# A change to a kernel

A Trainium2 kernel in Tile for eight cores. Each change is traced through the code before it is run; then its result is given, and at the end why.

## The inputs

From the reference program:

~~~python
kernel_name = 'mk_adj_resnorm_d1_adj_r2_eda5fe'
~~~

The reference program's inputs, by name, type and shape, before any split over the cores:

~~~text
x: bfloat16 [64, 128, 512]
adj: bfloat16 [64, 128, 128]
L0_gnn_n2e_q_w: bfloat16 [512, 512]
L0_gnn_n2e_q_b: bfloat16 [512]
L0_gnn_n2e_k_w: bfloat16 [512, 512]
L0_gnn_n2e_k_b: bfloat16 [512]
L0_gnn_n2e_v_w: bfloat16 [512, 512]
L0_gnn_n2e_v_b: bfloat16 [512]
L0_gnn_e2n_q_w: bfloat16 [512, 512]
L0_gnn_e2n_q_b: bfloat16 [512]
L0_gnn_e2n_k_w: bfloat16 [512, 512]
L0_gnn_e2n_k_b: bfloat16 [512]
L0_gnn_e2n_v_w: bfloat16 [512, 512]
L0_gnn_e2n_v_b: bfloat16 [512]
L0_gnn_norm1_g: bfloat16 [512]
L0_gnn_norm1_b: bfloat16 [512]
L0_gnn_norm2_g: bfloat16 [512]
L0_gnn_norm2_b: bfloat16 [512]
L0_gnn_norm3_g: bfloat16 [512]
L0_gnn_norm3_b: bfloat16 [512]
L0_gnn_ffn_w1: bfloat16 [2048, 512]
L0_gnn_ffn_b1: bfloat16 [2048]
L0_gnn_ffn_w2: bfloat16 [512, 2048]
L0_gnn_ffn_b2: bfloat16 [512]
~~~

## The kernel

This version passes the check below.

~~~python
from concourse import mybir
import concourse.bass as bass
import concourse.replica_groups as rg
from concourse.libnrt import PhysicalAddress
from concourse.masks import make_identity
BF = mybir.dt.bfloat16
F32 = mybir.dt.float32
ACT = mybir.ActivationFunctionType
OP = mybir.AluOpType
AX = mybir.AxisListType
ADD_MIN = None
NG = 8
P = 128
D = 512
H = 8
EPS = 1e-5
NEG = -1e30
def input_shard_spec():
    ax = ("core_a", "core_b", "hbm")
    return {"x": (ax, None, None), "adj": (ax, None, None)}
def kernel(tc, ins, outs):
    nc = tc.nc
    out = outs[0][:]
    W = {k[len("L0_gnn_"):]: v[:] for k, v in ins.items() if k.startswith("L0_gnn_")}
    x, adj = ins["x"][:], ins["adj"][:]
    import contextlib
    es = contextlib.ExitStack()
    with es:
        const = es.enter_context(tc.sbuf_pool(name="const", bufs=1))
        wp = es.enter_context(tc.sbuf_pool(name="wp", bufs=1))
        stg = es.enter_context(tc.sbuf_pool(name="stg", bufs=4))
        act = es.enter_context(tc.sbuf_pool(name="act", bufs=2))
        att = es.enter_context(tc.sbuf_pool(name="att", bufs=2))
        sml = es.enter_context(tc.sbuf_pool(name="sml", bufs=4))
        ps_s = es.enter_context(tc.psum_pool(name="ps_s", bufs=4))
        ps_t = es.enter_context(tc.psum_pool(name="ps_t", bufs=2))
        ps_m = es.enter_context(tc.psum_pool(name="ps_m", bufs=2))
        dram = es.enter_context(tc.tile_pool(name="dram", bufs=1, space=bass.MemoryType.DRAM))
        idb = const.tile([P, P], BF, name="idb")
        make_identity(nc, idb[:])
        mhalf = const.tile([P, 1], F32, name="mhalf")
        nc.gpsimd.memset(mhalf[:], -0.5)
        xn = const.tile([P, NG, D], BF, name="xn")
        xr = x.rearrange("g p f -> p g f")
        def load_w(ap, eng):
            t = stg.tile([P, 4, D], BF, name="wn", tag="wn")
            eng.dma_start(out=t[:], in_=ap)
            return t
        def wsrc(name):
            return W[name].rearrange("(c p) i -> p c i", p=P)
        rowsA = ["n2e_q_b", "n2e_k_b"]
        rowsB = ["e2n_q_b", "e2n_k_b", "norm1_g", "norm1_b", "norm2_g", "norm2_b", "ffn_b1"]
        NA, NR = 8, 4 * 6 + 16 + 8
        NB = NR - NA
        vrowA = const.tile([NA, P], BF, name="vrowA")
        vrowB = att.tile([P, 4, P], BF, name="vrowB", tag="bb", bufs=1)[0:NB, 0, :]
        col = {}
        def load_rows(names, t, r0, base, eng):
            for nme in names:
                n = W[nme].shape[0] // P
                eng.dma_start(out=t[r0 - base:r0 - base + n, :], in_=W[nme].rearrange("(c p) -> c p", p=P))
                col[nme] = r0
                r0 += n
        bc = {}
        def load_bc(nme):
            t = const.tile([P, D], BF, name="bc_" + nme)
            nc.sync.dma_start(out=t[:], in_=W[nme].unsqueeze(0).to_broadcast([P, D]))
            bc[nme] = t
        wn = {}
        nc.sync.dma_start(out=xn[:, 0:2, :], in_=xr[:, 0:2, :])
        wn["n2e_q_w"] = load_w(wsrc("n2e_q_w"), nc.scalar)
        load_rows(rowsA, vrowA, 0, 0, nc.sync)
        nc.sync.dma_start(out=xn[:, 2:4, :], in_=xr[:, 2:4, :])
        wn["n2e_k_w"] = load_w(wsrc("n2e_k_w"), nc.scalar)
        adn = const.tile([P, NG, P], BF, name="adn")
        nc.scalar.dma_start(out=adn[:], in_=adj.rearrange("g p f -> p g f"))
        load_rows(rowsB, vrowB, NA, NA, nc.gpsimd)
        wn["n2e_v_w"] = load_w(wsrc("n2e_v_w"), nc.sync)
        load_bc("n2e_v_b")
        nc.sync.dma_start(out=xn[:, 4:8, :], in_=xr[:, 4:8, :])
        wn["e2n_k_w"] = load_w(wsrc("e2n_k_w"), nc.sync)
        for nme in ["e2n_v_b", "norm2_g", "norm2_b", "ffn_b2", "norm3_g", "norm3_b"]:
            load_bc(nme)
        PE, DVE, SCA, POOL = (mybir.EngineType.PE, mybir.EngineType.DVE, mybir.EngineType.Activation, mybir.EngineType.Pool)
        evi = [0]
        def evac(dst, src):
            evi[0] += 1
            if evi[0] % 3 == 0:
                nc.scalar.activation(dst, src, ACT.Copy)
            else:
                nc.vector.tensor_copy(dst, src)
        vcol = const.tile([P, NR], F32, name="vcol")
        vcolb = const.tile([P, NR], BF, name="vcolb")
        def do_vcol(vrow, r0, n):
            pt = ps_t.tile([P, 8, P], BF, name="tp", tag="tp")
            nc.tensor.transpose(pt[:, 0, 0:n], vrow, idb[0:n, 0:n])
            nc.vector.tensor_copy(vcol[:, r0:r0 + n], pt[:, 0, 0:n])
            nc.vector.tensor_copy(vcolb[:, r0:r0 + n], pt[:, 0, 0:n])
        def vc(nme, c):
            k = col[nme] + c
            return vcol[:, k:k + 1]
        wT = {}
        for nme in ["n2e_q_w", "n2e_k_w", "n2e_v_w", "e2n_q_w", "e2n_k_w", "e2n_v_w"]:
            wT[nme] = wp.tile([P, 4, D], BF, name="T_" + nme)
        w1T = wp.tile([P, 4, 4 * D], BF, name="w1T")
        w2T = wp.tile([P, 16, D], BF, name="w2T")
        xT = [const.tile([P, 4, D], BF, name=f"xT{h}") for h in range(2)]
        mB = const.tile([P, NG, P], BF, name="mB")
        mBT = const.tile([P, NG, P], BF, name="mBT")
        r3 = const.tile([P, NG, D], BF, name="r3")
        k2b = const.tile([P, 4], F32, name="k2b")
        v2b = const.tile([P, D], F32, name="v2b")
        b1c = const.tile([P, 16], F32, name="b1c")
        cb2 = const.tile([P, D], BF, name="cb2")
        qT = [act.tile([P, 4, D], BF, name="qT", tag="qT") for h in range(2)]
        kT = [act.tile([P, 4, D], BF, name="kT", tag="kT") for h in range(2)]
        q2T = [act.tile([P, 4, D], BF, name="q2T", tag="q2T") for h in range(2)]
        k2T = [act.tile([P, 4, D], BF, name="k2T", tag="k2T") for h in range(2)]
        n1T = [act.tile([P, 4, D], BF, name="n1T", tag="n1T") for h in range(2)]
        n2T = [act.tile([P, 4, D], BF, name="n2T", tag="n2T") for h in range(2)]
        def tw_units(t, dst):
            def one(i2):
                pt = ps_t.tile([P, 2, 4, P], BF, name="tp", tag="tp")
                for k in range(2):
                    for oc in range(4):
                        ic = i2 * 2 + k
                        nc.tensor.transpose(pt[:, k, oc, :], t[:, oc, ic * P:(ic + 1) * P], idb[:])
                evac(dst[:, i2 * 2:i2 * 2 + 2, :], pt[:].rearrange("p k o f -> p k (o f)"))
            return [lambda i2=i2: one(i2) for i2 in range(2)]
        def xT_units(h):
            def one(g):
                pt = ps_t.tile([P, 4, 2, P], BF, name="tp", tag="tp")
                for k in range(2):
                    for c in range(4):
                        nc.tensor.transpose(pt[:, c, k, :], xn[:, h * 4 + g + k, c * P:(c + 1) * P], idb[:])
                evac(xT[h][:, :, g * P:(g + 2) * P], pt[:].rearrange("p c k f -> p c (k f)"))
            return [lambda g=g: one(g) for g in (0, 2)]
        def do_masks():
            nc.vector.tensor_scalar(out=mB[:], in0=adn[:], scalar1=0.0, scalar2=NEG, op0=OP.is_le, op1=OP.mult)
            pt = ps_t.tile([P, NG, P], BF, name="tp", tag="tp")
            for g in range(NG):
                nc.tensor.transpose(pt[:, g, :], mB[:, g, :], idb[:])
            nc.vector.tensor_copy(mBT[:], pt[:])
        def proj_units(dst, wt, src, bias_fn):
            def one(oc):
                pm = ps_m.tile([P, D], F32, name="mm", tag="mm")
                for ic in range(4):
                    nc.tensor.matmul(pm[:], lhsT=wt[:, ic, oc * P:(oc + 1) * P], rhs=src[:, ic, :],
                                     start=(ic == 0), stop=(ic == 3))
                nc.scalar.activation(dst[:, oc, :], pm[:], ACT.Identity, bias=bias_fn(oc))
            return [lambda oc=oc: one(oc) for oc in range(4)]
        def k2_units(hf, pr):
            ts = slice(pr * 256, pr * 256 + 256)
            def one(o2):
                pm = ps_m.tile([P, 2, 256], F32, name="mm", tag="mm")
                for k in range(2):
                    oc = o2 * 2 + k
                    for ic in range(4):
                        nc.tensor.matmul(pm[:, k, :], lhsT=wT["e2n_k_w"][:, ic, oc * P:(oc + 1) * P],
                                         rhs=n1T[hf][:, ic, ts], start=(ic == 0), stop=(ic == 3))
                nc.vector.tensor_tensor(out=k2T[hf][:, o2 * 2:o2 * 2 + 2, ts], in0=pm[:],
                                        in1=k2b[:, o2 * 2:o2 * 2 + 2].unsqueeze(2).to_broadcast([P, 2, 256]), op=OP.add)
            return [lambda o2=o2: one(o2) for o2 in range(2)]
        b0n1 = col["norm1_b"]
        def k2b_unit():
            pm = ps_m.tile([P, D], F32, name="mm", tag="mm")
            for oc in range(4):
                for ic in range(4):
                    nc.tensor.matmul(pm[:, oc:oc + 1], lhsT=wT["e2n_k_w"][:, ic, oc * P:(oc + 1) * P],
                                     rhs=vcolb[:, b0n1 + ic:b0n1 + ic + 1], start=(ic == 0), stop=(ic == 3))
            kb = col["e2n_k_b"]
            nc.vector.tensor_tensor(out=k2b[:], in0=pm[:, 0:4], in1=vcol[:, kb:kb + 4], op=OP.add)
            for ic in range(4):
                nc.vector.tensor_scalar(out=wT["e2n_k_w"][:, ic, :], in0=wT["e2n_k_w"][:, ic, :],
                                        scalar1=vc("norm1_g", ic), scalar2=None, op0=OP.mult)
        def v2b_unit():
            bb = att.tile([P, 4, P], BF, name="bb", tag="bb", bufs=1)
            nc.vector.tensor_copy(bb[:], vcolb[:, b0n1:b0n1 + 4].unsqueeze(2).to_broadcast([P, 4, P]))
            pm = ps_m.tile([P, D], F32, name="mm", tag="mm")
            for ic in range(4):
                nc.tensor.matmul(pm[:], lhsT=bb[:, ic, :], rhs=wT["e2n_v_w"][:, ic, :], start=(ic == 0), stop=(ic == 3))
            nc.vector.tensor_tensor(out=v2b[:], in0=pm[:], in1=bc["e2n_v_b"][:], op=OP.add)
            for ic in range(4):
                nc.vector.tensor_scalar(out=wT["e2n_v_w"][:, ic, :], in0=wT["e2n_v_w"][:, ic, :],
                                        scalar1=vc("norm1_g", ic), scalar2=None, op0=OP.mult)
        def w1_units():
            b0 = col["norm2_b"]
            kb = col["ffn_b1"]
            res = []
            def bias(q):
                pb = ps_m.tile([P, D], F32, name="mm", tag="mm")
                for oc in range(4):
                    f = q * 4 + oc
                    for ic in range(4):
                        nc.tensor.matmul(pb[:, oc:oc + 1], lhsT=w1T[:, ic, f * P:(f + 1) * P],
                                         rhs=vcolb[:, b0 + ic:b0 + ic + 1], start=(ic == 0), stop=(ic == 3))
                nc.vector.tensor_tensor(out=b1c[:, q * 4:q * 4 + 4], in0=pb[:, 0:4],
                                        in1=vcol[:, kb + q * 4:kb + q * 4 + 4], op=OP.add)
                for ic in range(4):
                    nc.vector.tensor_scalar(out=w1T[:, ic, q * D:(q + 1) * D], in0=w1T[:, ic, q * D:(q + 1) * D],
                                            scalar1=vc("norm2_g", ic), scalar2=None, op0=OP.mult)
            for q in range(4):
                res += tw_units(w1n[q], w1T[:, :, q * D:(q + 1) * D]) + [lambda q=q: bias(q)]
            return res
        def w2_units():
            res = []
            for q in range(4):
                res += tw_units(w2n[q], w2T[:, q * 4:(q + 1) * 4, :])
            return res
        w1n = [None] * 4
        w2n = [None] * 4
        def load_w1():
            for q in range(4):
                w1n[q] = load_w(W["ffn_w1"][q * D:(q + 1) * D, :].rearrange("(c p) i -> p c i", p=P), nc.sync)
        def load_w2():
            for q in range(4):
                w2n[q] = load_w(W["ffn_w2"][:, q * D:(q + 1) * D].rearrange("(c p) i -> p c i", p=P), nc.sync)
        class Att:
            def __init__(self, kind, g):
                self.kind, self.g = kind, g
                self.hf, self.gi = divmod(g, 4)
                self.ts = slice(self.gi * P, (self.gi + 1) * P)
                if kind == 1:
                    self.q, self.k, self.mask, self.wv, self.src = qT[self.hf], kT[self.hf], mBT, wT["n2e_v_w"], xT[self.hf]
                else:
                    self.q, self.k, self.mask, self.wv, self.src = q2T[self.hf], k2T[self.hf], mB, wT["e2n_v_w"], n1T[self.hf]
            def scores(self):
                self.sc = [ps_s.tile([P, 4, P], F32, name="sc", tag="sc") for _ in range(2)]
                self.nmx = sml.tile([P, H], F32, name="nmx", tag="nmx")
                self.sm = sml.tile([P, H], F32, name="sm", tag="sm")
                for a in range(2):
                    r = slice(64 * a, 64 * a + 64)
                    for c in range(4):
                        nc.tensor.matmul(self.sc[a][:, c, :], lhsT=self.q[r, c, self.ts], rhs=self.k[r, c, self.ts],
                                         start=True, stop=True)
            def maskmax(self):
                for c in range(4):
                    for a in range(2):
                        h = 2 * c + a
                        nc.vector.tensor_tensor_reduce(out=self.sc[a][:, c, :], in0=self.sc[a][:, c, :],
                                                       in1=self.mask[:, self.g, :], scale=-0.125, scalar=3e38,
                                                       op0=OP.add, op1=OP.min, accum_out=self.nmx[:, h:h + 1])
            def vproj(self):
                self.v = att.tile([P, D], BF, name="v", tag="v", bufs=3)
                pm = ps_m.tile([P, D], F32, name="mm", tag="mm")
                for ic in range(4):
                    nc.tensor.matmul(pm[:], lhsT=self.src[:, ic, self.ts], rhs=self.wv[:, ic, :],
                                     start=(ic == 0), stop=(ic == 3))
                nc.scalar.activation(self.v[:], pm[:], ACT.Copy)
            def exp(self, a):
                if a == 0:
                    self.w = att.tile([P, 2, 4, P], BF, name="w", tag="w")
                for c in range(4):
                    h = 2 * c + a
                    nc.scalar.activation(self.w[:, a, c, :], self.sc[a][:, c, :], ACT.Exp, bias=self.nmx[:, h:h + 1],
                                         scale=-1.0, accum_out=self.sm[:, h:h + 1])
            def wtrans(self):
                self.pt = ps_t.tile([P, 2, 4, P], BF, name="tp", tag="tp")
                for a in range(2):
                    for c in range(4):
                        nc.tensor.transpose(self.pt[:, a, c, :], self.w[:, a, c, :], idb[:])
            def wevac(self):
                self.wt = att.tile([P, 2, 4, P], BF, name="wt", tag="wt")
                nc.vector.tensor_copy(self.wt[:], self.pt[:])
                self.rs = sml.tile([P, H], F32, name="rs", tag="rs")
                nc.vector.reciprocal(self.rs[:], self.sm[:])
            def av(self):
                self.pav = ps_m.tile([P, H, 64], F32, name="av", tag="mm")
                for h in range(H):
                    nc.tensor.matmul(self.pav[:, h, :], lhsT=self.wt[:, h % 2, h // 2, :],
                                     rhs=self.v[:, h * 64:(h + 1) * 64], start=True, stop=True)
            def zmul(self):
                self.z = att.tile([P, D], F32, name="z", tag="z")
                nc.vector.tensor_tensor(out=self.z[:].rearrange("p (h d) -> p h d", h=H), in0=self.pav[:],
                                        in1=self.rs[:].unsqueeze(2).to_broadcast([P, H, 64]), op=OP.mult)
            def xv(self):
                g = self.g
                if self.kind == 1:
                    self.xvt = r3[:, g, :]
                    nc.gpsimd.tensor_tensor(out=self.xvt, in0=xn[:, g, :], in1=bc["n2e_v_b"][:], op=OP.add)
                else:
                    t = att.tile([P, D], BF, name="xv", tag="xb")
                    self.xvt = t[:]
                    nc.gpsimd.tensor_tensor(out=self.xvt, in0=xn[:, g, :], in1=v2b[:], op=OP.add)
            def resid(self):
                nc.gpsimd.tensor_tensor(out=self.z[:], in0=self.z[:], in1=self.xvt, op=OP.add)
            def bn(self):
                self.mv = sml.tile([P, 2], F32, name="mv", tag="mv")
                self.rstd = sml.tile([P, 1], F32, name="rstd", tag="rstd")
                ln_stats(self.z[:], self.mv, self.rstd)
            def apply(self):
                self.n = att.tile([P, D], BF, name="n1", tag="n1")
                nc.vector.tensor_scalar(out=self.n[:], in0=self.z[:], scalar1=self.mv[:, 0:1], scalar2=self.rstd[:],
                                        op0=OP.subtract, op1=OP.mult)
            def to_T(self):
                self.pt2 = ps_t.tile([P, 4, P], BF, name="tp", tag="tp")
                for c in range(4):
                    nc.tensor.transpose(self.pt2[:, c, :], self.n[:, c * P:(c + 1) * P], idb[:])
            def Tevac(self):
                dst = (n1T if self.kind == 1 else n2T)[self.hf]
                nc.vector.tensor_copy(dst[:, :, self.ts], self.pt2[:])
            def mk_r3(self):
                if self.kind == 2:
                    g = self.g
                    nc.gpsimd.tensor_tensor(out=r3[:, g, :], in0=self.n[:], in1=bc["norm2_g"][:], op=OP.mult)
                    nc.gpsimd.tensor_tensor(out=r3[:, g, :], in0=r3[:, g, :], in1=cb2[:], op=OP.add)
        def ln_stats(z, mv, rstd):
            st = sml.tile([P, 6], F32, name="st", tag="st")
            nc.vector.bn_stats(st[:], z)
            nc.vector.bn_aggr(mv[:], st[:])
            nc.gpsimd.tensor_scalar(out=rstd[:], in0=mv[:, 1:2], scalar1=EPS, scalar2=None, op0=OP.add)
            nc.gpsimd.tensor_tensor(out=rstd[:], in0=rstd[:], in1=mhalf[:], op=OP.pow)
        def ln(z, dst):
            mv = sml.tile([P, 2], F32, name="mv", tag="mv")
            rstd = sml.tile([P, 1], F32, name="rstd", tag="rstd")
            ln_stats(z, mv, rstd)
            nc.vector.tensor_scalar(out=dst, in0=z, scalar1=mv[:, 0:1], scalar2=rstd[:], op0=OP.subtract, op1=OP.mult)
        def run(units):
            for u in units:
                u()
        fq = []
        def fill(n):
            for _ in range(n):
                if fq:
                    fq.pop(0)()
        order = [(1, g) for g in range(NG)] + [(2, g) for g in range(NG)]
        jobs = [Att(k, g) for k, g in order]
        def J(i):
            return jobs[i] if 0 <= i < len(jobs) else None
        hTs = [None, None]
        def ffn1_units(hf):
            hTs[hf] = act.tile([P, 16, D], BF, name="hT", tag="hT", bufs=1)
            def one(f):
                pm = ps_m.tile([P, D], F32, name="mm", tag="mm")
                for ic in range(4):
                    nc.tensor.matmul(pm[:], lhsT=w1T[:, ic, f * P:(f + 1) * P], rhs=n2T[hf][:, ic, :],
                                     start=(ic == 0), stop=(ic == 3))
                nc.scalar.activation(hTs[hf][:, f, :], pm[:], ACT.Gelu, bias=b1c[:, f:f + 1])
            return [lambda f=f: one(f) for f in range(16)]
        zf = [None] * NG
        def ffn2_units(g, pool, tag):
            hf, gi = divmod(g, 4)
            st = {}
            def piece(q):
                if q == 0:
                    st["pm"] = pool.tile([P, D], F32, name="y", tag=tag)
                for f in range(q * 4, q * 4 + 4):
                    nc.tensor.matmul(st["pm"][:], lhsT=hTs[hf][:, f, gi * P:(gi + 1) * P], rhs=w2T[:, f, :],
                                     start=(f == 0), stop=(f == 15))
                if q == 3:
                    zf[g] = att.tile([P, D], F32, name="zf", tag="zf", bufs=4)
                    nc.vector.tensor_tensor(out=zf[g][:], in0=st["pm"][:], in1=r3[:, g, :], op=OP.add)
            return [lambda q=q: piece(q) for q in range(4)]
        def slot(t, f1=1, f2=1):
            a, b, c, d = J(t), J(t - 1), J(t - 2), J(t - 3)
            if c:
                c.av()
                c.zmul()
                c.xv()
                c.resid()
            if d:
                d.apply()
                d.mk_r3()
            if a:
                a.scores()
            if b:
                b.exp(0)
                b.exp(1)
            if a:
                a.maskmax()
                a.vproj()
            fill(f1)
            if c:
                c.bn()
            if d:
                d.to_T()
                d.Tevac()
            if b:
                b.wtrans()
                b.wevac()
            fill(f2)
        with tc.manual_schedule(engines={PE, DVE, SCA, POOL}):
            run(xT_units(0)[:1])
            run(tw_units(wn["n2e_q_w"], wT["n2e_q_w"])[:1])
            run(xT_units(0)[1:])
            run(tw_units(wn["n2e_q_w"], wT["n2e_q_w"])[1:])
            do_vcol(vrowA[:], 0, NA)
            run(proj_units(qT[0], wT["n2e_q_w"], xT[0], lambda c: vc("n2e_q_b", c)))
            run(tw_units(wn["n2e_k_w"], wT["n2e_k_w"]))
            do_masks()
            run(proj_units(kT[0], wT["n2e_k_w"], xT[0], lambda c: vc("n2e_k_b", c)))
            for nme, eng in (("e2n_v_w", nc.sync), ("e2n_q_w", nc.sync)):
                wn[nme] = load_w(wsrc(nme), eng)
            run(tw_units(wn["n2e_v_w"], wT["n2e_v_w"]))
            do_vcol(vrowB, NA, NB)
            nc.gpsimd.tensor_tensor(out=cb2[:], in0=bc["norm2_b"][:], in1=bc["ffn_b2"][:], op=OP.add)
            fq += xT_units(1)
            fq += proj_units(qT[1], wT["n2e_q_w"], xT[1], lambda c: vc("n2e_q_b", c))
            fq += proj_units(kT[1], wT["n2e_k_w"], xT[1], lambda c: vc("n2e_k_b", c))
            slot(0, 1, 2)
            slot(1, 1, 2)
            slot(2, 1, 2)
            slot(3, 1, 99)
            for nme in ("e2n_k_w", "e2n_v_w", "e2n_q_w"):
                fq += tw_units(wn[nme], wT[nme])
                fq += {"e2n_k_w": [k2b_unit], "e2n_v_w": [v2b_unit], "e2n_q_w": []}[nme]
            fq += proj_units(q2T[0], wT["e2n_q_w"], xT[0], lambda c: vc("e2n_q_b", c))
            load_w1()
            slot(4, 1, 3)
            slot(5, 1, 3)
            slot(6, 1, 3)
            fq[0:0] = proj_units(k2T[0], wT["e2n_k_w"], n1T[0], lambda c: k2b[:, c:c + 1])
            slot(7, 1, 99)
            fq += proj_units(q2T[1], wT["e2n_q_w"], xT[1], lambda c: vc("e2n_q_b", c))
            fq += w1_units()
            slot(8, 1, 2)
            slot(9, 1, 3)
            slot(10, 1, 3)
            load_w2()
            fq[0:0] = proj_units(k2T[1], wT["e2n_k_w"], n1T[1], lambda c: k2b[:, c:c + 1])
            slot(11, 1, 3)
            fq += w2_units()
            slot(12, 1, 4)
            slot(13, 1, 4)
            slot(14, 1, 99)
            fq += ffn1_units(0)
            fill(99)
            for g in range(4):
                fq += ffn2_units(g, ps_m, "mm")
            slot(15, 1, 3)
            slot(16, 1, 3)
            slot(17, 1, 3)
            slot(18, 1, 3)
            fill(99)
        recv = [dram.tile([7, P, D], BF, name=f"recv{g}") for g in range(NG)]
        with tc.collective(replica_groups=[list(range(8))], shared_outs=[r[:] for r in recv], sems=NG) as cc:
            def finish(g):
                z = zf[g]
                n3 = att.tile([P, D], BF, name="n3", tag="n1")
                ln(z[:], n3[:])
                xb = att.tile([P, D], BF, name="xb", tag="xb")
                nc.gpsimd.tensor_tensor(out=xb[:], in0=xn[:, g, :], in1=bc["norm3_b"][:], op=OP.add)
                nc.vector.tensor_tensor(out=n3[:], in0=n3[:], in1=bc["norm3_g"][:], op=OP.mult)
                t = att.tile([P, D], BF, name="t", tag="t")
                nc.vector.tensor_tensor(out=t[:], in0=n3[:], in1=xb[:], op=OP.add)
                y = r3[:, g, :]
                ln(t[:], y)
                nc.sync.dma_start(out=out[g], in_=y)
                for arm in tc.SwitchCoreId([mybir.EngineType.Pool, mybir.EngineType.SP], n=128):
                    lg = arm.logical
                    r = lg % 8
                    base = lg - r
                    root = PhysicalAddress.from_phys(rg.logical_to_physical_core_id(base, arm.node_id_4), node_id=arm.node_id_4)
                    if r == 0:
                        if g == 0:
                            cc.wait_entry_barrier(synchronizes=[recv[g][:]])
                        tot = 0
                        for k in range(1, 8):
                            ph = rg.logical_to_physical_core_id(base + k, arm.node_id_4)
                            tot += bin(rg.get_dma_mask_from_physical(ph, root.phys)).count("1")
                        cc.wait_inc(cc.sems[g], tot, acquire=[recv[g][:]])
                        dst = out.rearrange("(r g) p f -> r g p f", g=NG)[1:8, g]
                        nc.sync.dma_start(out=dst, in_=recv[g][:])
                    else:
                        cc.remote_dma(recv[g][r - 1], y, remote_sem=cc.sems[g], pid=root.pnc, routing_id=root.rid,
                                      dma_engine_mask=rg.get_dma_mask_from_physical(arm.pa.phys, root.phys))
            run(ffn1_units(1))
            for g in range(4):
                finish(g)
            for g in range(4, NG):
                run(ffn2_units(g, ps_s, "sc"))
                finish(g)
~~~

## The check

Each version is built for the chip and then run in the instruction-level simulator with its race detector on. The run must end, and the outputs must be finite and agree with the reference within bounds. A version can fail by a data race, a semaphore race, a deadlock, NaN or inf, wrong values, a read of memory that it has not written, or a refusal by the build. The simulator fills memory that was never written with NaN and refuses most reads of bytes that still belong to an earlier tile. Tile gives a tile its slot at its first write; tiles of one tag take their slots in the order in which the code first writes them, while other ready work may be reordered; a deadlock over slots is found when the kernel is built.

## Change 1, to the kernel above

~~~diff
--- before.py
+++ after.py
@@ -17,7 +17,14 @@
 NEG = -1e30
 def input_shard_spec():
     ax = ("core_a", "core_b", "hbm")
-    return {"x": (ax, None, None), "adj": (ax, None, None)}
+    pre = "L0_gnn_"
+    spec = {"x": (ax, None, None), "adj": (ax, None, None)}
+    for nme in ("e2n_q_w", "e2n_k_w", "e2n_v_w"):
+        spec[pre + nme] = (ax[:2], ax[2])
+    spec[pre + "ffn_w1"] = (ax, None)
+    spec[pre + "ffn_w2"] = (None, ax)
+    spec[pre + "ffn_b1"] = (ax,)
+    return spec
 def kernel(tc, ins, outs):
     nc = tc.nc
     out = outs[0][:]
@@ -28,7 +35,7 @@
     with es:
         const = es.enter_context(tc.sbuf_pool(name="const", bufs=1))
         wp = es.enter_context(tc.sbuf_pool(name="wp", bufs=1))
-        stg = es.enter_context(tc.sbuf_pool(name="stg", bufs=4))
+        stg = es.enter_context(tc.sbuf_pool(name="stg", bufs=1))
         act = es.enter_context(tc.sbuf_pool(name="act", bufs=2))
         att = es.enter_context(tc.sbuf_pool(name="att", bufs=2))
         sml = es.enter_context(tc.sbuf_pool(name="sml", bufs=4))
@@ -42,15 +49,16 @@
         nc.gpsimd.memset(mhalf[:], -0.5)
         xn = const.tile([P, NG, D], BF, name="xn")
         xr = x.rearrange("g p f -> p g f")
-        def load_w(ap, eng):
-            t = stg.tile([P, 4, D], BF, name="wn", tag="wn")
-            eng.dma_start(out=t[:], in_=ap)
+        stage = act.tile([P, 16, D], BF, name="stage", tag="hT", bufs=1)
+        def load_w(ap, eng, k):
+            t = stage[:, k * 4:k * 4 + 4, :]
+            eng.dma_start(out=t, in_=ap)
             return t
         def wsrc(name):
             return W[name].rearrange("(c p) i -> p c i", p=P)
         rowsA = ["n2e_q_b", "n2e_k_b"]
         rowsB = ["e2n_q_b", "e2n_k_b", "norm1_g", "norm1_b", "norm2_g", "norm2_b", "ffn_b1"]
-        NA, NR = 8, 4 * 6 + 16 + 8
+        NA, NR = 8, 4 * 6 + 2 + 8
         NB = NR - NA
         vrowA = const.tile([NA, P], BF, name="vrowA")
         vrowB = att.tile([P, 4, P], BF, name="vrowB", tag="bb", bufs=1)[0:NB, 0, :]
@@ -68,17 +76,23 @@
             bc[nme] = t
         wn = {}
         nc.sync.dma_start(out=xn[:, 0:2, :], in_=xr[:, 0:2, :])
-        wn["n2e_q_w"] = load_w(wsrc("n2e_q_w"), nc.scalar)
+        wn["n2e_q_w"] = load_w(wsrc("n2e_q_w"), nc.scalar, 0)
         load_rows(rowsA, vrowA, 0, 0, nc.sync)
         nc.sync.dma_start(out=xn[:, 2:4, :], in_=xr[:, 2:4, :])
-        wn["n2e_k_w"] = load_w(wsrc("n2e_k_w"), nc.scalar)
+        wn["n2e_k_w"] = load_w(wsrc("n2e_k_w"), nc.scalar, 1)
+        sE = stg.tile([P, 3, 256], BF, name="sE")
+        s1 = stage[:, 12:14, :]
+        s2 = stage[:, 14:16, :].rearrange("p a (b f) -> p (a b) f", f=256)
+        for k, nme in enumerate(("e2n_k_w", "e2n_v_w", "e2n_q_w")):
+            nc.scalar.dma_start(out=sE[:, k, :], in_=W[nme])
         adn = const.tile([P, NG, P], BF, name="adn")
         nc.scalar.dma_start(out=adn[:], in_=adj.rearrange("g p f -> p g f"))
         load_rows(rowsB, vrowB, NA, NA, nc.gpsimd)
-        wn["n2e_v_w"] = load_w(wsrc("n2e_v_w"), nc.sync)
+        wn["n2e_v_w"] = load_w(wsrc("n2e_v_w"), nc.sync, 2)
+        nc.sync.dma_start(out=s1, in_=W["ffn_w1"].rearrange("(c p) i -> p c i", p=P))
+        nc.sync.dma_start(out=s2, in_=W["ffn_w2"].rearrange("(c p) f -> p c f", p=P))
         load_bc("n2e_v_b")
         nc.sync.dma_start(out=xn[:, 4:8, :], in_=xr[:, 4:8, :])
-        wn["e2n_k_w"] = load_w(wsrc("e2n_k_w"), nc.sync)
         for nme in ["e2n_v_b", "norm2_g", "norm2_b", "ffn_b2", "norm3_g", "norm3_b"]:
             load_bc(nme)
         PE, DVE, SCA, POOL = (mybir.EngineType.PE, mybir.EngineType.DVE, mybir.EngineType.Activation, mybir.EngineType.Pool)
@@ -100,17 +114,31 @@
             k = col[nme] + c
             return vcol[:, k:k + 1]
         wT = {}
-        for nme in ["n2e_q_w", "n2e_k_w", "n2e_v_w", "e2n_q_w", "e2n_k_w", "e2n_v_w"]:
+        for nme in ["n2e_q_w", "n2e_k_w", "n2e_v_w"]:
             wT[nme] = wp.tile([P, 4, D], BF, name="T_" + nme)
-        w1T = wp.tile([P, 4, 4 * D], BF, name="w1T")
-        w2T = wp.tile([P, 16, D], BF, name="w2T")
+        WE, WF = 768, 2052
+        mineE = wp.tile([P, WE], BF, name="mineE")
+        mineF = wp.tile([P, WF], BF, name="mineF")
+        allE = wp.tile([P, 8, WE], BF, name="allE")
+        allF = wp.tile([P, 8, WF], BF, name="allF")
+        def w1_lhs(ic, f):
+            return allF[:, f // 2, ic * 256 + (f % 2) * P:ic * 256 + (f % 2) * P + P]
+        def w2_rhs(f):
+            return allF[:, f // 2, 1024 + (f % 2) * D:1024 + (f % 2) * D + D]
+        def k2_lhs(ic, oc):
+            return allE[:, 2 * oc + ic // 2, (ic % 2) * 384:(ic % 2) * 384 + P]
+        def v2_rhs(ic):
+            return allE[:, ic // 2::2, (ic % 2) * 384 + P:(ic % 2) * 384 + 256]
+        def q2_lhs(ic, oc):
+            return allE[:, 2 * oc + ic // 2, (ic % 2) * 384 + 256:(ic % 2) * 384 + 384]
+        def n2e_lhs(nme):
+            return lambda ic, oc: wT[nme][:, ic, oc * P:(oc + 1) * P]
         xT = [const.tile([P, 4, D], BF, name=f"xT{h}") for h in range(2)]
         mB = const.tile([P, NG, P], BF, name="mB")
         mBT = const.tile([P, NG, P], BF, name="mBT")
         r3 = const.tile([P, NG, D], BF, name="r3")
         k2b = const.tile([P, 4], F32, name="k2b")
         v2b = const.tile([P, D], F32, name="v2b")
-        b1c = const.tile([P, 16], F32, name="b1c")
         cb2 = const.tile([P, D], BF, name="cb2")
         qT = [act.tile([P, 4, D], BF, name="qT", tag="qT") for h in range(2)]
         kT = [act.tile([P, 4, D], BF, name="kT", tag="kT") for h in range(2)]
@@ -145,85 +173,66 @@
             def one(oc):
                 pm = ps_m.tile([P, D], F32, name="mm", tag="mm")
                 for ic in range(4):
-                    nc.tensor.matmul(pm[:], lhsT=wt[:, ic, oc * P:(oc + 1) * P], rhs=src[:, ic, :],
+                    nc.tensor.matmul(pm[:], lhsT=wt(ic, oc), rhs=src[:, ic, :],
                                      start=(ic == 0), stop=(ic == 3))
                 nc.scalar.activation(dst[:, oc, :], pm[:], ACT.Identity, bias=bias_fn(oc))
             return [lambda oc=oc: one(oc) for oc in range(4)]
-        def k2_units(hf, pr):
-            ts = slice(pr * 256, pr * 256 + 256)
-            def one(o2):
-                pm = ps_m.tile([P, 2, 256], F32, name="mm", tag="mm")
-                for k in range(2):
-                    oc = o2 * 2 + k
-                    for ic in range(4):
-                        nc.tensor.matmul(pm[:, k, :], lhsT=wT["e2n_k_w"][:, ic, oc * P:(oc + 1) * P],
-                                         rhs=n1T[hf][:, ic, ts], start=(ic == 0), stop=(ic == 3))
-                nc.vector.tensor_tensor(out=k2T[hf][:, o2 * 2:o2 * 2 + 2, ts], in0=pm[:],
-                                        in1=k2b[:, o2 * 2:o2 * 2 + 2].unsqueeze(2).to_broadcast([P, 2, 256]), op=OP.add)
-            return [lambda o2=o2: one(o2) for o2 in range(2)]
         b0n1 = col["norm1_b"]
-        def k2b_unit():
+        def e2n_bias():
             pm = ps_m.tile([P, D], F32, name="mm", tag="mm")
             for oc in range(4):
                 for ic in range(4):
-                    nc.tensor.matmul(pm[:, oc:oc + 1], lhsT=wT["e2n_k_w"][:, ic, oc * P:(oc + 1) * P],
+                    nc.tensor.matmul(pm[:, oc:oc + 1], lhsT=k2_lhs(ic, oc),
                                      rhs=vcolb[:, b0n1 + ic:b0n1 + ic + 1], start=(ic == 0), stop=(ic == 3))
             kb = col["e2n_k_b"]
             nc.vector.tensor_tensor(out=k2b[:], in0=pm[:, 0:4], in1=vcol[:, kb:kb + 4], op=OP.add)
-            for ic in range(4):
-                nc.vector.tensor_scalar(out=wT["e2n_k_w"][:, ic, :], in0=wT["e2n_k_w"][:, ic, :],
-                                        scalar1=vc("norm1_g", ic), scalar2=None, op0=OP.mult)
-        def v2b_unit():
             bb = att.tile([P, 4, P], BF, name="bb", tag="bb", bufs=1)
             nc.vector.tensor_copy(bb[:], vcolb[:, b0n1:b0n1 + 4].unsqueeze(2).to_broadcast([P, 4, P]))
             pm = ps_m.tile([P, D], F32, name="mm", tag="mm")
             for ic in range(4):
-                nc.tensor.matmul(pm[:], lhsT=bb[:, ic, :], rhs=wT["e2n_v_w"][:, ic, :], start=(ic == 0), stop=(ic == 3))
+                nc.tensor.matmul(pm[:], lhsT=bb[:, ic, :], rhs=v2_rhs(ic), start=(ic == 0), stop=(ic == 3))
             nc.vector.tensor_tensor(out=v2b[:], in0=pm[:], in1=bc["e2n_v_b"][:], op=OP.add)
             for ic in range(4):
-                nc.vector.tensor_scalar(out=wT["e2n_v_w"][:, ic, :], in0=wT["e2n_v_w"][:, ic, :],
+                kv = allE[:, ic // 2::2, (ic % 2) * 384:(ic % 2) * 384 + 256]
+                nc.vector.tensor_scalar(out=kv, in0=kv,
                                         scalar1=vc("norm1_g", ic), scalar2=None, op0=OP.mult)
-        def w1_units():
-            b0 = col["norm2_b"]
-            kb = col["ffn_b1"]
-            res = []
-            def bias(q):
-                pb = ps_m.tile([P, D], F32, name="mm", tag="mm")
+        def prep_E():
+            pt = ps_t.tile([P, 8, P], BF, name="tp", tag="tp")
+            for j in range(2):
+                for k in range(3):
+                    nc.tensor.transpose(pt[:, 3 * j + k, :], sE[:, k, j * P:(j + 1) * P], idb[:])
+            nc.vector.tensor_copy(mineE[:], pt[:, 0:6, :].rearrange("p a b -> p (a b)"))
+        def prep_F():
+            pt = ps_t.tile([P, 4, 2, P], BF, name="tp", tag="tp")
+            for ic in range(4):
+                for c in range(2):
+                    nc.tensor.transpose(pt[:, ic, c, :], s1[:, c, ic * P:(ic + 1) * P], idb[:])
+            raw = att.tile([P, 4, 256], BF, name="raw", tag="w")
+            nc.vector.tensor_copy(raw[:], pt[:].rearrange("p a c f -> p a (c f)"))
+            pt = ps_t.tile([P, 2, 4, P], BF, name="tp", tag="tp")
+            for c in range(2):
                 for oc in range(4):
-                    f = q * 4 + oc
-                    for ic in range(4):
-                        nc.tensor.matmul(pb[:, oc:oc + 1], lhsT=w1T[:, ic, f * P:(f + 1) * P],
-                                         rhs=vcolb[:, b0 + ic:b0 + ic + 1], start=(ic == 0), stop=(ic == 3))
-                nc.vector.tensor_tensor(out=b1c[:, q * 4:q * 4 + 4], in0=pb[:, 0:4],
-                                        in1=vcol[:, kb + q * 4:kb + q * 4 + 4], op=OP.add)
+                    nc.tensor.transpose(pt[:, c, oc, :], s2[:, oc, c * P:(c + 1) * P], idb[:])
+            nc.scalar.activation(mineF[:, 1024:2048], pt[:].rearrange("p c o f -> p (c o f)"), ACT.Copy)
+            b0, kb = col["norm2_b"], col["ffn_b1"]
+            pm = ps_m.tile([P, D], F32, name="mm", tag="mm")
+            for c in range(2):
                 for ic in range(4):
-                    nc.vector.tensor_scalar(out=w1T[:, ic, q * D:(q + 1) * D], in0=w1T[:, ic, q * D:(q + 1) * D],
-                                            scalar1=vc("norm2_g", ic), scalar2=None, op0=OP.mult)
-            for q in range(4):
-                res += tw_units(w1n[q], w1T[:, :, q * D:(q + 1) * D]) + [lambda q=q: bias(q)]
-            return res
-        def w2_units():
-            res = []
-            for q in range(4):
-                res += tw_units(w2n[q], w2T[:, q * 4:(q + 1) * 4, :])
-            return res
-        w1n = [None] * 4
-        w2n = [None] * 4
-        def load_w1():
-            for q in range(4):
-                w1n[q] = load_w(W["ffn_w1"][q * D:(q + 1) * D, :].rearrange("(c p) i -> p c i", p=P), nc.sync)
-        def load_w2():
-            for q in range(4):
-                w2n[q] = load_w(W["ffn_w2"][:, q * D:(q + 1) * D].rearrange("(c p) i -> p c i", p=P), nc.sync)
+                    nc.tensor.matmul(pm[:, c:c + 1], lhsT=raw[:, ic, c * P:(c + 1) * P],
+                                     rhs=vcolb[:, b0 + ic:b0 + ic + 1], start=(ic == 0), stop=(ic == 3))
+            nc.vector.tensor_tensor(out=mineF[:, 2048:2052].bitcast(F32), in0=pm[:, 0:2], in1=vcol[:, kb:kb + 2], op=OP.add)
+            for ic in range(4):
+                nc.vector.tensor_scalar(out=mineF[:, ic * 256:(ic + 1) * 256], in0=raw[:, ic, :],
+                                        scalar1=vc("norm2_g", ic), scalar2=None, op0=OP.mult)
         class Att:
             def __init__(self, kind, g):
                 self.kind, self.g = kind, g
                 self.hf, self.gi = divmod(g, 4)
                 self.ts = slice(self.gi * P, (self.gi + 1) * P)
                 if kind == 1:
-                    self.q, self.k, self.mask, self.wv, self.src = qT[self.hf], kT[self.hf], mBT, wT["n2e_v_w"], xT[self.hf]
+                    self.q, self.k, self.mask, self.wv, self.src = qT[self.hf], kT[self.hf], mBT, (lambda ic: wT["n2e_v_w"][:, ic, :]), xT[self.hf]
                 else:
-                    self.q, self.k, self.mask, self.wv, self.src = q2T[self.hf], k2T[self.hf], mB, wT["e2n_v_w"], n1T[self.hf]
+                    self.q, self.k, self.mask, self.wv, self.src = q2T[self.hf], k2T[self.hf], mB, v2_rhs, n1T[self.hf]
             def scores(self):
                 self.sc = [ps_s.tile([P, 4, P], F32, name="sc", tag="sc") for _ in range(2)]
                 self.nmx = sml.tile([P, H], F32, name="nmx", tag="nmx")
@@ -244,7 +253,7 @@
                 self.v = att.tile([P, D], BF, name="v", tag="v", bufs=3)
                 pm = ps_m.tile([P, D], F32, name="mm", tag="mm")
                 for ic in range(4):
-                    nc.tensor.matmul(pm[:], lhsT=self.src[:, ic, self.ts], rhs=self.wv[:, ic, :],
+                    nc.tensor.matmul(pm[:], lhsT=self.src[:, ic, self.ts], rhs=self.wv(ic),
                                      start=(ic == 0), stop=(ic == 3))
                 nc.scalar.activation(self.v[:], pm[:], ACT.Copy)
             def exp(self, a):
@@ -333,21 +342,25 @@
             def one(f):
                 pm = ps_m.tile([P, D], F32, name="mm", tag="mm")
                 for ic in range(4):
-                    nc.tensor.matmul(pm[:], lhsT=w1T[:, ic, f * P:(f + 1) * P], rhs=n2T[hf][:, ic, :],
+                    nc.tensor.matmul(pm[:], lhsT=w1_lhs(ic, f), rhs=n2T[hf][:, ic, :],
                                      start=(ic == 0), stop=(ic == 3))
-                nc.scalar.activation(hTs[hf][:, f, :], pm[:], ACT.Gelu, bias=b1c[:, f:f + 1])
+                nc.scalar.activation(hTs[hf][:, f, :], pm[:], ACT.Gelu, bias=allF[:, f // 2, 2048 + 2 * (f % 2):2050 + 2 * (f % 2)].bitcast(F32))
             return [lambda f=f: one(f) for f in range(16)]
         zf = [None] * NG
-        def ffn2_units(g, pool, tag):
+        def ffn2_units(g, pool, tag, ident):
             hf, gi = divmod(g, 4)
             st = {}
             def piece(q):
                 if q == 0:
                     st["pm"] = pool.tile([P, D], F32, name="y", tag=tag)
+                    if ident:
+                        nc.tensor.matmul(st["pm"][:], lhsT=idb[:], rhs=r3[:, g, :], start=True, stop=False)
                 for f in range(q * 4, q * 4 + 4):
-                    nc.tensor.matmul(st["pm"][:], lhsT=hTs[hf][:, f, gi * P:(gi + 1) * P], rhs=w2T[:, f, :],
-                                     start=(f == 0), stop=(f == 15))
-                if q == 3:
+                    nc.tensor.matmul(st["pm"][:], lhsT=hTs[hf][:, f, gi * P:(gi + 1) * P], rhs=w2_rhs(f),
+                                     start=(f == 0 and not ident), stop=(f == 15))
+                if q == 3 and ident:
+                    zf[g] = st["pm"]
+                elif q == 3:
                     zf[g] = att.tile([P, D], F32, name="zf", tag="zf", bufs=4)
                     nc.vector.tensor_tensor(out=zf[g][:], in0=st["pm"][:], in1=r3[:, g, :], op=OP.add)
             return [lambda q=q: piece(q) for q in range(4)]
@@ -379,73 +392,34 @@
                 b.wtrans()
                 b.wevac()
             fill(f2)
-        with tc.manual_schedule(engines={PE, DVE, SCA, POOL}):
-            run(xT_units(0)[:1])
-            run(tw_units(wn["n2e_q_w"], wT["n2e_q_w"])[:1])
-            run(xT_units(0)[1:])
-            run(tw_units(wn["n2e_q_w"], wT["n2e_q_w"])[1:])
-            do_vcol(vrowA[:], 0, NA)
-            run(proj_units(qT[0], wT["n2e_q_w"], xT[0], lambda c: vc("n2e_q_b", c)))
-            run(tw_units(wn["n2e_k_w"], wT["n2e_k_w"]))
-            do_masks()
-            run(proj_units(kT[0], wT["n2e_k_w"], xT[0], lambda c: vc("n2e_k_b", c)))
-            for nme, eng in (("e2n_v_w", nc.sync), ("e2n_q_w", nc.sync)):
-                wn[nme] = load_w(wsrc(nme), eng)
-            run(tw_units(wn["n2e_v_w"], wT["n2e_v_w"]))
-            do_vcol(vrowB, NA, NB)
-            nc.gpsimd.tensor_tensor(out=cb2[:], in0=bc["norm2_b"][:], in1=bc["ffn_b2"][:], op=OP.add)
-            fq += xT_units(1)
-            fq += proj_units(qT[1], wT["n2e_q_w"], xT[1], lambda c: vc("n2e_q_b", c))
-            fq += proj_units(kT[1], wT["n2e_k_w"], xT[1], lambda c: vc("n2e_k_b", c))
-            slot(0, 1, 2)
-            slot(1, 1, 2)
-            slot(2, 1, 2)
-            slot(3, 1, 99)
-            for nme in ("e2n_k_w", "e2n_v_w", "e2n_q_w"):
-                fq += tw_units(wn[nme], wT[nme])
-                fq += {"e2n_k_w": [k2b_unit], "e2n_v_w": [v2b_unit], "e2n_q_w": []}[nme]
-            fq += proj_units(q2T[0], wT["e2n_q_w"], xT[0], lambda c: vc("e2n_q_b", c))
-            load_w1()
-            slot(4, 1, 3)
-            slot(5, 1, 3)
-            slot(6, 1, 3)
-            fq[0:0] = proj_units(k2T[0], wT["e2n_k_w"], n1T[0], lambda c: k2b[:, c:c + 1])
-            slot(7, 1, 99)
-            fq += proj_units(q2T[1], wT["e2n_q_w"], xT[1], lambda c: vc("e2n_q_b", c))
-            fq += w1_units()
-            slot(8, 1, 2)
-            slot(9, 1, 3)
-            slot(10, 1, 3)
-            load_w2()
-            fq[0:0] = proj_units(k2T[1], wT["e2n_k_w"], n1T[1], lambda c: k2b[:, c:c + 1])
-            slot(11, 1, 3)
-            fq += w2_units()
-            slot(12, 1, 4)
-            slot(13, 1, 4)
-            slot(14, 1, 99)
-            fq += ffn1_units(0)
-            fill(99)
-            for g in range(4):
-                fq += ffn2_units(g, ps_m, "mm")
-            slot(15, 1, 3)
-            slot(16, 1, 3)
-            slot(17, 1, 3)
-            slot(18, 1, 3)
-            fill(99)
-        recv = [dram.tile([7, P, D], BF, name=f"recv{g}") for g in range(NG)]
-        with tc.collective(replica_groups=[list(range(8))], shared_outs=[r[:] for r in recv], sems=NG) as cc:
-            def finish(g):
-                z = zf[g]
+        class Fin:
+            def __init__(self, g):
+                self.g = g
+            def s1(self):
+                g = self.g
+                self.xb = att.tile([P, D], BF, name="xb", tag="xb")
+                nc.gpsimd.tensor_tensor(out=self.xb[:], in0=xn[:, g, :], in1=bc["norm3_b"][:], op=OP.add)
+                self.mv = sml.tile([P, 2], F32, name="mv", tag="mv")
+                self.rstd = sml.tile([P, 1], F32, name="rstd", tag="rstd")
+                ln_stats(zf[g][:], self.mv, self.rstd)
+            def s2(self):
+                g = self.g
                 n3 = att.tile([P, D], BF, name="n3", tag="n1")
-                ln(z[:], n3[:])
-                xb = att.tile([P, D], BF, name="xb", tag="xb")
-                nc.gpsimd.tensor_tensor(out=xb[:], in0=xn[:, g, :], in1=bc["norm3_b"][:], op=OP.add)
-                nc.vector.tensor_tensor(out=n3[:], in0=n3[:], in1=bc["norm3_g"][:], op=OP.mult)
-                t = att.tile([P, D], BF, name="t", tag="t")
-                nc.vector.tensor_tensor(out=t[:], in0=n3[:], in1=xb[:], op=OP.add)
+                nc.vector.scalar_tensor_tensor(out=n3[:], in0=zf[g][:], scalar=self.mv[:, 0:1], in1=bc["norm3_g"][:],
+                                               op0=OP.subtract, op1=OP.mult)
+                self.t = att.tile([P, D], BF, name="t", tag="t")
+                nc.vector.scalar_tensor_tensor(out=self.t[:], in0=n3[:], scalar=self.rstd[:], in1=self.xb[:],
+                                               op0=OP.mult, op1=OP.add)
+                self.mv2 = sml.tile([P, 2], F32, name="mv2", tag="mv2")
+                self.rstd2 = sml.tile([P, 1], F32, name="rstd2", tag="rstd2")
+                ln_stats(self.t[:], self.mv2, self.rstd2)
+            def s3(self):
+                nc.vector.tensor_scalar(out=r3[:, self.g, :], in0=self.t[:], scalar1=self.mv2[:, 0:1],
+                                        scalar2=self.rstd2[:], op0=OP.subtract, op1=OP.mult)
+            def s4(self):
+                g = self.g
                 y = r3[:, g, :]
-                ln(t[:], y)
-                nc.sync.dma_start(out=out[g], in_=y)
+                nc.scalar.dma_start(out=out[g], in_=y)
                 for arm in tc.SwitchCoreId([mybir.EngineType.Pool, mybir.EngineType.SP], n=128):
                     lg = arm.logical
                     r = lg % 8
@@ -464,9 +438,85 @@
                     else:
                         cc.remote_dma(recv[g][r - 1], y, remote_sem=cc.sems[g], pid=root.pnc, routing_id=root.rid,
                                       dma_engine_mask=rg.get_dma_mask_from_physical(arm.pa.phys, root.phys))
-            run(ffn1_units(1))
+        recv = [dram.tile([7, P, D], BF, name=f"recv{g}") for g in range(NG)]
+        with tc.collective(replica_groups=[list(range(8))], shared_outs=[allE[:], allF[:]] + [r[:] for r in recv],
+                           sems=NG + 2) as cc, tc.manual_schedule(engines={PE, DVE, SCA, POOL}):
+            run(xT_units(0)[:1])
+            run(tw_units(wn["n2e_q_w"], wT["n2e_q_w"])[:1])
+            run(xT_units(0)[1:])
+            run(tw_units(wn["n2e_q_w"], wT["n2e_q_w"])[1:])
+            do_vcol(vrowA[:], 0, NA)
+            run(proj_units(qT[0], n2e_lhs("n2e_q_w"), xT[0], lambda c: vc("n2e_q_b", c)))
+            run(tw_units(wn["n2e_k_w"], wT["n2e_k_w"]))
+            prep_E()
+            inc = cc.remote_dma_broadcast_einops(allE[:], mineE[:], remote_sem=cc.sems[NG], repeat="R p f -> S p R f")
+            cc.wait_inc(cc.sems[NG], inc, acquire=[allE[:]])
+            do_masks()
+            run(proj_units(kT[0], n2e_lhs("n2e_k_w"), xT[0], lambda c: vc("n2e_k_b", c)))
+            run(tw_units(wn["n2e_v_w"], wT["n2e_v_w"]))
+            do_vcol(vrowB, NA, NB)
+            prep_F()
+            inc = cc.remote_dma_broadcast_einops(allF[:], mineF[:], remote_sem=cc.sems[NG + 1], repeat="R p f -> S p R f")
+            cc.wait_inc(cc.sems[NG + 1], inc, acquire=[allF[:]])
+            nc.gpsimd.tensor_tensor(out=cb2[:], in0=bc["norm2_b"][:], in1=bc["ffn_b2"][:], op=OP.add)
+            fq += xT_units(1)
+            fq += proj_units(qT[1], n2e_lhs("n2e_q_w"), xT[1], lambda c: vc("n2e_q_b", c))
+            fq += proj_units(kT[1], n2e_lhs("n2e_k_w"), xT[1], lambda c: vc("n2e_k_b", c))
+            slot(0, 1, 1)
+            slot(1, 1, 2)
+            slot(2, 1, 2)
+            slot(3, 1, 1)
+            fq += [e2n_bias]
+            slot(4, 1, 1)
+            fq += proj_units(q2T[0], q2_lhs, xT[0], lambda c: vc("e2n_q_b", c))
+            slot(5, 1, 1)
+            slot(6, 1, 1)
+            fq[0:0] = proj_units(k2T[0], k2_lhs, n1T[0], lambda c: k2b[:, c:c + 1])
+            slot(7, 1, 99)
+            fq += proj_units(q2T[1], q2_lhs, xT[1], lambda c: vc("e2n_q_b", c))
+            slot(8, 1, 1)
+            slot(9, 1, 1)
+            slot(10, 0, 0)
+            fq[0:0] = proj_units(k2T[1], k2_lhs, n1T[1], lambda c: k2b[:, c:c + 1])
+            slot(11, 1, 99)
+            slot(12)
+            slot(13)
+            slot(14)
+            fq += ffn1_units(0)
+            fill(99)
             for g in range(4):
-                finish(g)
+                fq += ffn2_units(g, ps_m, "mm", False)
+            fin = [Fin(g) for g in range(NG)]
+            slot(15, 1, 3)
+            slot(16, 1, 3)
+            fin[0].s1()
+            slot(17, 1, 3)
+            fin[0].s2()
+            fin[1].s1()
+            slot(18, 1, 3)
+            fill(99)
+            fin[0].s3()
+            hu = ffn1_units(1)
+            run(hu[:4])
+            fin[1].s2()
+            fin[0].s4()
+            fin[2].s1()
+            run(hu[4:8])
+            fin[1].s3()
+            fin[2].s2()
+            fin[1].s4()
+            fin[3].s1()
+            run(hu[8:12])
+            fin[2].s3()
+            fin[3].s2()
+            fin[2].s4()
+            run(hu[12:])
+            fin[3].s3()
+            fin[3].s4()
             for g in range(4, NG):
-                run(ffn2_units(g, ps_s, "sc"))
-                finish(g)
+                run(ffn2_units(g, ps_s, "sc", True))
+                for h, st in ((g - 1, "s3"), (g - 1, "s4"), (g, "s1"), (g, "s2")):
+                    if h >= 4:
+                        getattr(fin[h], st)()
+            fin[7].s3()
+            fin[7].s4()
~~~

### Trace

1. The diff in order.
 - `input_shard_spec` shards three e2n weights, `ffn_w1`, `ffn_w2` and `ffn_b1`.
 - `stg` drops to `bufs=1`. `stage` [P,16,D] takes tag "hT". `load_w` returns slices of it.
 - NR is 34. `sE`, `s1` and `s2` hold the shards.
 - `mineE/mineF/allE/allF` replace three wT tiles, `w1T`, `w2T` and `b1c`.
 - Index helpers, `e2n_bias`, `prep_E` and `prep_F` replace the weight units. `k2_units` goes.
 - `ffn2_units` gains `ident`. `Fin` replaces `finish` and its output DMA moves to ACT.
 - The collective now encloses the manual schedule and holds two broadcasts with two waits. Fill counts change.

2. Shard shapes. (`ax[:2]`, `ax[2]`) cuts [512,512] into 4 by 2, so each core holds [128,256], which fits `sE[:, k, :]`. `ffn_w1` becomes [256,512] and fits `stage[:, 12:14, :]`. `ffn_w2` becomes [512,256], and 2*512 viewed as 4*256 fits. Loads k=0,1,2 use rows 0:4, 4:8 and 8:12, so nothing overlaps. rowsB counts 6*4+2=26, and 34-8=26 agrees with NB.

3. Does rank order match the indices? Rank is 2*(row block)+(column half). For oc=3, ic=2, `k2_lhs` reads rank 7 at offset 0. Rank 7 holds output rows 384..511 and inputs 256..511, and j=0 is input block 2. `prep_E` puts block 3j+k at (3j+k)*128, so k, v and q sit at 0, 128 and 256 inside each 384, as the helpers say. `v2_rhs(2)` takes ranks 1,3,5,7, which are output blocks 0..3 in order: [P,4,128], 512 elements for `pm[:]` of 512. The element counts agree; only the rank of the access pattern differs.

4. F layout. For f=15, `w1_lhs` reads rank 7 at ic*256+128, where `prep_F` put c=1. `w2_rhs(15)` reads 1024+512, where the transposes of `s2[:, oc, 128:256]` land. The bias pair takes bf16 columns 2048:2052, two fp32 values. One row is 2052*2=4104 bytes and the pair starts at 4096; both divide by 4, so the alignment that the Trainium skill's SBUF page requires holds at every rank. The bias is formed from `raw` before scaling, as before. All of 0:1024, 1024:2048 and 2048:2052 is written before the send, and all 768 columns of mineE too.

5. Is scaled data scaled twice or too early? `kv` covers 256 columns, k and v only; q stays raw, as the old code left it. `e2n_bias` reads raw k and v first, and Tile sees the overlap on `allE`. Peers send `mineE`, not `allE`, so in-place scaling cannot leak, and local scaling follows `cc.wait_inc(cc.sems[NG], inc, acquire=[allE[:]])`.

6. Could a broadcast hang? Each core does prep_E, sends E, waits E, sends F, waits F. Before sending E no core waits on a peer's data, and sending F needs only wait E, which all sends of E satisfy. The semaphores NG and NG+1 are separate from 0..7 and `sems=NG + 2` covers them. What a remote send does about peer entry is not printed; the earlier non-root arm also sent with no explicit barrier. The root still executes `cc.wait_entry_barrier` at g=0, now after its own broadcast. Whether that second use is accepted is outside the printed lines.

7. Slots. `stage` and both `hT` tiles share one slot. The last reads of `stage` are prep_F's transposes, far before ffn1(0). ffn2 for g=0..3 is emptied by `fill(99)` before `hu[:4]` writes the second hT. `raw` borrows tag "w" and is read only inside prep_F, before slot 1 first writes a `w`. SBUF shrinks: 58.5 KiB goes and about 50.5 KiB comes.

8. Fill counts. Before slot 0 the queue holds 2+4+4=10 units. Slots 0..3 take 2+3+3+2=10, so xT[1], qT[1] and kT[1] are ready for slot 4, with no spare. Slot 4 runs `e2n_bias`. Slots 5 and 6 take the four q2T[0] units. k2T[0] needs n1T of g=3, written by `Tevac` in slot 6, and runs in slot 7. Slots 8 and 9 take q2T[1], slot 10 takes none, and k2T[1] runs in slot 11 after g=7's Tevac in slot 10. Slot 12 is the first reader. v2b's first reader is slot 10.

9. Tail. Slots 15..18 take four pieces each, so zf[0] exists after slot 15 and fin[0].s1 follows slot 16. fin[1].s1 follows slot 17, whose fills came after zf[1]. Tag "xb" with two slots is written in the order J14, fin0, J15, fin1; fin0's last read is in `fin[0].s2()`, which precedes `fin[1].s1()`. For tag "t", fin[0].s3 precedes fin[1].s2, and so on to the end.

10. `ident` half. The identity matmul opens with start=True, f=0 has start False, f=15 stops: one chain per bank, adding r3 before s3 overwrites it. Four y tiles fit four "sc" slots. `zf[g]` is then PSUM; bn_stats and scalar_tensor_tensor run on DVE with one PSUM tensor, which the Trainium skill's PSUM page allows, and no Pool instruction reads it. The algebra (z-m)*g, then times rstd plus xb, equals the old form.

11. The waits inside Pool's fixed order: the root's Pool stalls in fin[0].s4 until seven peers send g=0. Those peers need nothing later from the root, so it resumes. ACT's `out[g]` DMA waits for s3 on DVE, whose inputs are emitted earlier.

12. Weighing: layout, counts and slots close. The riskiest new access is peers' writes into `allE`, closed locally by the acquire on sems[NG] with its returned count. What remains is builder behaviour at the entry barrier and at the switch inside the manual schedule. The forecast is a pass.

Verdict before the run: it passes the check (chance of passing: 72 in 100).

### Result

The version produced NaN or inf.

~~~text
concourse.bass_interp.WorkerFailure: Worker process crashed during simulation: 4 (exit code 1)
Worker 4 raised bass_rust.NonfiniteError: mineF_177 has 1 nan elements, 0.0003807261208576998%
~~~

## Trying a fix

The message names `mineF` on worker 4: 1 NaN among 128*2052 = 262656 elements, which is 0.00038%. Thus the whole tile is being judged as bf16, likely where the F broadcast reads it. Columns 2048:2052 are no bf16 numbers: the change stores two fp32 biases there through `.bitcast(F32)`. Each low half holds mantissa bits, and a pattern with all eight bf16 exponent bits set and a nonzero remainder reads as NaN although the fp32 bias is finite. About 254 of 65536 patterns do so, and a core has 256 such halves. Step 4 checked alignment only. The payload must hold real bf16 numbers: a rounded bias and its remainder, summed into fp32 after receipt. This keeps `WF` and nearly all bias precision, without relying on how a reinterpreted send is judged. `mineE` has no such pair; the Gelu read of `allF` is mended too.

~~~diff
--- before.py
+++ after.py
@@ -140,4 +140,5 @@
         k2b = const.tile([P, 4], F32, name="k2b")
         v2b = const.tile([P, D], F32, name="v2b")
+        b1c = const.tile([P, 16], F32, name="b1c")
         cb2 = const.tile([P, D], BF, name="cb2")
         qT = [act.tile([P, 4, D], BF, name="qT", tag="qT") for h in range(2)]
@@ -221,5 +222,8 @@
                     nc.tensor.matmul(pm[:, c:c + 1], lhsT=raw[:, ic, c * P:(c + 1) * P],
                                      rhs=vcolb[:, b0 + ic:b0 + ic + 1], start=(ic == 0), stop=(ic == 3))
-            nc.vector.tensor_tensor(out=mineF[:, 2048:2052].bitcast(F32), in0=pm[:, 0:2], in1=vcol[:, kb:kb + 2], op=OP.add)
+            bf = sml.tile([P, 2], F32, name="bf", tag="bf")
+            nc.vector.tensor_tensor(out=bf[:], in0=pm[:, 0:2], in1=vcol[:, kb:kb + 2], op=OP.add)
+            nc.vector.tensor_copy(mineF[:, 2048:2050], bf[:])
+            nc.vector.tensor_tensor(out=mineF[:, 2050:2052], in0=bf[:], in1=mineF[:, 2048:2050], op=OP.subtract)
             for ic in range(4):
                 nc.vector.tensor_scalar(out=mineF[:, ic * 256:(ic + 1) * 256], in0=raw[:, ic, :],
@@ -345,5 +349,5 @@
                     nc.tensor.matmul(pm[:], lhsT=w1_lhs(ic, f), rhs=n2T[hf][:, ic, :],
                                      start=(ic == 0), stop=(ic == 3))
-                nc.scalar.activation(hTs[hf][:, f, :], pm[:], ACT.Gelu, bias=allF[:, f // 2, 2048 + 2 * (f % 2):2050 + 2 * (f % 2)].bitcast(F32))
+                nc.scalar.activation(hTs[hf][:, f, :], pm[:], ACT.Gelu, bias=b1c[:, f:f + 1])
             return [lambda f=f: one(f) for f in range(16)]
         zf = [None] * NG
@@ -483,4 +487,6 @@
             slot(13)
             slot(14)
+            nc.vector.tensor_tensor(out=b1c[:].rearrange("p (r c) -> p r c", c=2), in0=allF[:, :, 2048:2050],
+                                    in1=allF[:, :, 2050:2052], op=OP.add)
             fq += ffn1_units(0)
             fill(99)
~~~

Every element of `mineF` is now a finite bf16 number. Rank r's columns c become `b1c` column 2r+c, which is f. The addition follows the acquire on `allF` and precedes the first Gelu. The space grows by one 64-byte row and four small slots. The build already accepted the schedule inside the collective, so the remaining risk is a race or ordering fault in the F exchange or in the tail, which the early stop hid. Chance of passing: 80 in 100.

The patched version passed the check.

The run confirms that `mineF` no longer trips the check and that the exchange and tail pass; the patched version was not run on a chip. The patch takes the mixed payload away and so quiets the check; it mends nothing that a chip would get wrong. It costs a slightly rounded bias and three small DVE instructions: the copy, the subtraction and the sum after receipt. Sending the biases in an F32 tile of their own would also do. "Step 4 checked alignment only" is false: it also checked layout, bias before scaling, and complete writes. No run tested the hunks separately.

## Why change 1 failed

The rule that decides the case is that the simulator judges the elements that an instruction or a DMA reads in the dtype of the view through which it reads them, and the broadcast reads `mineF[:]` as bf16, so finite fp32 values do not make that read finite. The rule comes from the simulator's source. Before the change the bias stayed in the F32 tile `b1c`, and no weights were sent.

On a chip only the checker objects: the broadcast copies bytes between bf16 tiles and the reader bitcasts them back to fp32.

The trace in hindsight. Step 4 stood on the failing line and closed once "both divide by 4" and the writes were settled. It did not ask what the same columns are when read as bf16. The declaration `mineF = wp.tile([P, WF], BF, name="mineF")` beside `.bitcast(F32)`, with the check's demand for finite values, raised that question.

Step 6 has each core wait for E before sending F, and step 11 has the root's Pool stall until seven peers send. Both are wrong: by default `cc.wait_inc` executes nothing, and later accesses to the acquired buffers wait. Neither decides the result.

Step 7's "about 50.5 KiB comes" does not recount: `sE`, `mineE`, `mineF`, `allE` and `allF` come to about 51.1 KiB, against about 60 removed, so SBUF still shrinks. The small tiles of the patched version do not alter that.

To carry over. Where a change packs values of one dtype into a tile declared with another through `bitcast`, work out what each element is in the dtype of every view through which it is read; the low half of an fp32, read as bf16, is NaN about once in 256.
